# A change to a kernel

A Trainium2 kernel in raw Bass. Each change is traced through the code before it is run; then its result is given, and at the end why.

## The inputs

From the reference program:

~~~python
kernel_name = 'mk_decoder_preln_d1_seqx_r8_14d6cb'
~~~

The reference program's inputs, by name, type and shape:

~~~text
x: float32 [8, 128, 256]
ctx_2048: float32 [8, 128, 256]
L0_attn_W_dq: float32 [256, 128]
L0_attn_W_uq: float32 [128, 224]
L0_attn_W_qr: float32 [128, 32]
L0_attn_W_dkv: float32 [256, 170]
L0_attn_W_ukv: float32 [170, 480]
L0_attn_W_kr: float32 [256, 32]
L0_attn_W_o: float32 [256, 256]
L0_attn_q_ln_w: float32 [128]
L0_attn_q_ln_b: float32 [128]
L0_attn_kv_ln_w: float32 [170]
L0_attn_kv_ln_b: float32 [170]
L0_xattn_Wh: float32 [2, 128, 128]
L0_xattn_wg_w: float32 [256, 256]
L0_xattn_wo_w: float32 [256, 256]
L0_xattn_gn_gamma: float32 [256]
L0_xattn_gn_beta: float32 [256]
L0_ffn_gate_w: float32 [16, 256]
L0_ffn_w_gate_up: float32 [16, 256, 352]
L0_ffn_w_down: float32 [16, 176, 256]
L0_ffn_shared_gate_up: float32 [256, 704]
L0_ffn_shared_down: float32 [352, 256]
~~~

## The kernel

This version passes the check below. Parts that the changes do not touch are left out, as marked.

~~~python
import numpy as np
import concourse.bass as bass
from concourse import mybir
from contextlib import ExitStack
T = 128
B = 8
D = 256
KD = D // 128
H, DH = 16, 16
HN = 14
NOPE = HN * DH
ROPE = (H - HN) * DH
QP = D // 2
KP = 2 * D // 3
KPH = KP // 2
MW = QP + KP + 2 * ROPE
QW = D + ROPE
CH = 4
NC = H // CH
HD = 128
XH = D // HD
E = 16
I = 176
IH = I // 2
SI = 2 * I
SLOTS = 2 * B * T
BLOCKS = (SLOTS + E * (T - 1)) // T
LN_EPS, GN_EPS = 1e-5, 1e-3
MASKED = -1e30
DUMMY = SLOTS
RB = 4
PAIRS = B // 2
EARLY = 6
C_ID, C_ROPE, C_HEAD, C_DECAY = 0, 128, 128 + 4 * DH, 128 + 4 * DH + 8
C_IOTA = C_DECAY + XH * T
C_N = C_IOTA + E
R_THR, R_LOW, R_BLK, R_SLOT, R_TOK, R_DUMMY = (int(v) for v in np.cumsum([0, B, E * E, BLOCKS, T, 2 * B]))
R_N = R_DUMMY + BLOCKS
# ... lines 39 to 54 left out
def routing_constants():
# ... lines 56 to 58 left out
    c[:, R_LOW:R_LOW + E * E] = (np.arange(E)[None, :] < np.arange(E)[:, None]).reshape(1, -1)
    c[:, R_BLK:R_BLK + BLOCKS] = np.arange(BLOCKS)
    c[:, R_SLOT:R_SLOT + T] = np.arange(T)
    c[:, R_TOK:R_TOK + B] = T * np.arange(B)
    c[:, R_TOK + B:R_TOK + 2 * B] = p + 1
    c[:, R_DUMMY:R_DUMMY + BLOCKS] = DUMMY + T * np.arange(BLOCKS) + p + 1
    return c
def bf16_constants():
    p = np.arange(128)
    c = np.concatenate([np.eye(128), np.where(p[None, :] <= p[:, None], 0.0, MASKED), p[:, None] < p[None, :]], 1)
    return c.astype(mybir.dt.np(mybir.dt.bfloat16))
def decoder_layer(nc, x, ctx_in, table, table_b, table_r, w_m, w_q, w_kv, w_out, ln_q, ln_kv, wh, wg, wo, gn,
                  gate, w_gu, w_dn, s_gu_d, s_dn_d, out):
    f32, bf16, i32 = mybir.dt.float32, mybir.dt.bfloat16, mybir.dt.int32
    ALU, ACT, AX = mybir.AluOpType, mybir.ActivationFunctionType, mybir.AxisListType
    ctx = ExitStack()
    with ctx:
        def sb(name, shape, dt=f32):
            return ctx.enter_context(nc.sbuf_tensor(name, shape, dt))
        def sem(name):
            return ctx.enter_context(nc.semaphore(name))
        ffn_in = nc.dram_tensor("ffn_in", [B * T, D], f32).ap()
        expert_out = nc.dram_tensor("expert_out", [DUMMY + BLOCKS * T, D], f32).ap()
        tab = sb("tab", [128, C_N])
        wm_s = sb("wm_s", [128, KD, MW])
        idf = tab[:, C_ID:C_ID + 128]
        tabr = wm_s[:].rearrange("p k n -> p (k n)")[:, 0:R_N]
        tabb = sb("tabb", [128, 3 * 128], bf16)
        idb, maskb, trib = (tabb[:, i * 128:(i + 1) * 128] for i in range(3))
# ... lines 88 to 102 left out
        x_s = sb("x_s", [128, B, D])
        x1_s = sb("x1_s", [128, B, D])
        qx_s = sb("qx_s", [128, B, 4, T])
        ck_s = sb("ck_s", [128, XH, B, T])
        cv_s = sb("cv_s", [128, B, XH, HD])
        kbd = sb("kbd", [128, 2, 2, 8, T])
        xh = sb("xh", [128, 2, D])
        xT = sb("xT", [128, 2, KD, T])
        lat = sb("lat", [128, 2, QP + KP])
        cqT = sb("cqT", [128, 2, T])
        ckvT = sb("ckvT", [KPH, 2, 2, T])
        qk = sb("qk", [128, 2, 2 * D])
        rope_t = sb("rope_t", [128, 2, 2, 2 * ROPE])
        v_s = sb("v_s", [128, 3, H, DH + 1])
        qkT = sb("qkT", [128, 2, 4, T])
        mx = sb("mx", [128, 2, CH])
        sc_s = sb("sc_s", [128, 2, CH, T])
        pr_s = sb("pr_s", [128, 2, CH, T])
        prT = sb("prT", [128, 2, CH, T])
        rden = sb("rden", [128, 2, H])
        o_s = sb("o_s", [128, 2, D])
        oT = sb("oT", [128, 2, KD, T])
        xb = sb("xb", [128, 2, D])
        xbT = sb("xbT", [128, 2, KD, T])
        cs = qx_s[:].rearrange("p b k t -> p (b k t)")[:, 0:B * D].rearrange("p (b d) -> p b d", b=B)
        cT = pr_s[:].rearrange("p r h t -> p (r h t)").rearrange("p (h j t) -> p h j t", h=XH, j=4)
        st = sb("st", [128, 2, 6])
        ag = sb("ag", [128, 2, 2, 2])
        ve = sb("ve", [128, 2, 2, 1])
        rs = sb("rs", [128, 2, 2, 1])
        agp = sb("agp", [128, 2, 2, 2, 2])
        vep = sb("vep", [128, 2, 2, 2])
        rsp = sb("rsp", [128, 2, 2, 2])
        ag2 = sb("ag2", [128, 2, 2, 2])
        ve2 = sb("ve2", [128, 2, 2])
        rs2 = sb("rs2", [128, 2, 2])
        LX, LX1 = range(2)
        MIX, FFN = range(2)
        bank = [ctx.enter_context(nc.psum_tensor(f"bank{i}", [128, 512], f32)) for i in range(8)]
        NX = 3
        XPARTS = [(0, 1), (1, 3), (3, 8)]
        s_x = [sem(f"s_x{i}") for i in range(NX)]
        s_tab, s_tabb, s_wm, s_wq, s_wkv, s_lnv, s_wout, s_ctx0, s_ctx1, s_wh, s_wgo, s_gate, s_shw, s_gu, s_dn = [
            sem(n) for n in "s_tab s_tabb s_wm s_wq s_wkv s_lnv s_wout s_ctx0 s_ctx1 s_wh s_wgo s_gate s_shw s_gu s_dn".split()]
        s_tabr, s_id = sem("s_tabr"), sem("s_id")
        c_bf, c_set = sem("c_bf"), sem("c_set")
        p_t1, p_m1, p_t2, p_kv, p_q, p_t3, p_s, p_pt, p_pv, p_t5, p_wo, p_bt, p_bq, p_sc = [
            sem(n) for n in "p_t1 p_m1 p_t2 p_kv p_q p_t3 p_s p_pt p_pv p_t5 p_wo p_bt p_bq p_sc".split()]
        p_gt, a_gt = sem("p_gt"), sem("a_gt")
        p_ct, p_ck, p_cv = sem("p_ct"), sem("p_ck"), sem("p_cv")
        chain = sem("chain")
        v_xv, v_xh, v_q, v_sc, v_mx, v_x1, v_x1v, v_xb, v_mv, v_lat, v_on = [
            sem(n) for n in "v_xv v_xh v_q v_sc v_mx v_x1 v_x1v v_xb v_mv v_lat v_on".split()]
        a_exp, a_kv, a_ot, a_xT, a_qkT, a_prT, a_bt, a_bq, a_lat, a_ct, a_ck, a_cv = [
            sem(n) for n in "a_exp a_kv a_ot a_xT a_qkT a_prT a_bt a_bq a_lat a_ct a_ck a_cv".split()]
        g_x, g_m, g_x1, g_kbd = [sem(n) for n in "g_x g_m g_x1 g_kbd".split()]
        v_at, p_o, v_ov, g_o, v_yh, p_ty, a_ty, g_z, p_xo, v_x2v, g_x2, v_xf, p_tf, a_tf, p_lg = [
            sem(n) for n in "v_at p_o v_ov g_o v_yh p_ty a_ty g_z p_xo v_x2v g_x2 v_xf p_tf a_tf p_lg".split()]
        a_x2, p_su = sem("a_x2"), sem("p_su")
        v_lg, a_re, v_top, p_rk, v_pos, v_blk = [sem(n) for n in "v_lg a_re v_top p_rk v_pos v_blk".split()]
        v_hot, p_tb, v_idx, d_xf = [sem(n) for n in "v_hot p_tb v_idx d_xf".split()]
        p_sg, a_sg, v_sh, p_sT, a_sT, p_sd, v_sd = [sem(n) for n in "p_sg a_sg v_sh p_sT a_sT p_sd v_sd".split()]
        d_bx = [sem(f"d_bx{i}") for i in range(RB)]
        d_by = [sem(f"d_by{i}") for i in range(RB)]
        p_bT, v_bT, p_gu, a_si, v_h, p_hT, a_hT, p_dn, v_y = [
            sem(n) for n in "p_bT v_bT p_gu a_si v_h p_hT a_hT p_dn v_y".split()]
        d_g = [sem(f"d_g{i}") for i in range(B)]
        v_f1, v_f2, d_out = sem("v_f1"), sem("v_f2"), sem("d_out")
        def carve(t, cols):
            flat, at = t
            t[1] = at + cols
            return flat[:, at:at + cols]
        scr = [sc_s[:].rearrange("p r h t -> p (r h t)"), 0]
        prr = [pr_s[:].rearrange("p r h t -> p (r h t)"), 0]
        ptr = [prT[:].rearrange("p r h t -> p (r h t)"), 0]
        qtr = [qkT[:].rearrange("p r h t -> p (r h t)"), 0]
        qkr = [qk[:].rearrange("p r t -> p (r t)"), 0]
        aT = carve(scr, XH * T).rearrange("p (h t) -> p h t", h=XH)
        atmp = carve(scr, XH * T).rearrange("p (h t) -> p h t", h=XH)
        yh = [xh, xb]
        yT = [xT, xbT]
        zT = [oT, prr[0][:, 0:KD * 2 * T].rearrange("p (k b t) -> p k b t", k=KD, b=2)]
        mix_bank = [0, 6, 7, 1]
        gate_bank = [4, 4, 2, 5]
        cross_bank = [3, 0]
        xfT = ck_s
        lg = carve(qtr, B * E).rearrange("p (t e) -> p t e", t=B)
        ex = carve(qtr, B * E).rearrange("p (t e) -> p t e", t=B)
        prob = carve(qtr, B * E).rearrange("p (t e) -> p t e", t=B)
# ... lines 192 to 198 left out
        posi = sb("posi", [128, 3, 2 * B], i32)
        posf = sb("posf", [128, 3, 2 * B])
        bcmp = carve(qkr, BLOCKS * E)[0:1, :].rearrange("p (a b) -> p a b", a=BLOCKS)
        be = sb("be", [1, 2, BLOCKS])
# ... lines 203 to 211 left out
        hot = carve(qxr, B * T).bitcast(bf16).rearrange("p (n t) -> p n t", n=2 * B)
        num = carve(qxr, 2 * B * BLOCKS).rearrange("p (n b) -> p n b", n=2 * B)
        num_b = carve(qxr, 2 * B * BLOCKS).bitcast(bf16).rearrange("p (f n b) -> p f n b", f=2, n=2 * B)
        bx = carve(qxr, RB * D).rearrange("p (r n) -> p r n", r=RB)
        yg = [half.rearrange("p (r k d) -> p r k d", r=B // 2, k=2) for half in
# ... lines 217 to 224 left out
        def xpart(b):
            return [i for i, (lo, hi) in enumerate(XPARTS) if lo <= b < hi][0]
        block = ctx.enter_context(nc.Block())
        @block.sync
        def _(sp):
            xv = x.rearrange("b p d -> p b d")
            cv = ctx_in.rearrange("b p d -> p b d")
            sp.dma_start(x_s[:, 0:1, :], xv[:, 0:1, :]).then_inc(s_x[0], 16)
            sp.dma_start(tab[:, C_ID:C_ID + 128], table[:, C_ID:C_ID + 128]).then_inc(s_id, 16)
            sp.dma_start(wm_s[:], w_m.rearrange("(k p) n -> p k n", p=128)).then_inc(s_wm, 16)
            sp.dma_start(cs[:, 0:4, :], cv[:, 0:4, :]).then_inc(s_ctx0, 16)
# ... lines 236 to 259 left out
            sp.wait_ge(p_m1, B)
            sp.dma_start(tabr, table_r).then_inc(s_tabr, 16)
            sp.wait_ge(p_s, NC * B)
            sp.dma_start(sdn_s[:, 0:2, :], s_dn_d[0:256, :].rearrange("(k p) n -> p k n", p=128)).then_inc(s_shw, 16)
# ... lines 264 to 273 left out
            sp.wait_ge(d_out, 16 * B)
        @block.gpsimd
        def _(pool):
            nc.gpsimd.memset(halfpow[:], -0.5).then_inc(c_set, 1)
            nc.gpsimd.memset(v_s[:, :, :, DH:DH + 1], 1.0).then_inc(c_set, 1)
            pool.wait_ge(c_set, 2)
            def rsqrt(kind, b, ready, done):
                pool.wait_ge(ready, b + 1)
                nc.gpsimd.tensor_tensor(rs[:, kind, b % 2, :], ve[:, kind, b % 2, :], halfpow[:, 0:1],
                                        ALU.pow).then_inc(done, 1)
            def rsqrt_latent(b):
                pool.wait_ge(v_mv, b + 1)
                nc.gpsimd.tensor_tensor(rs2[:, b % 2, :], ve2[:, b % 2, :], halfpow[:], ALU.pow).then_inc(g_m, 1)
            def expand(b, g):
                pool.wait_ge(a_qkT, b + 1)
                if b >= 2:
                    pool.wait_ge(p_s, NC * (b - 2) + 2 * (g + 1))
                nc.gpsimd.tensor_tensor(
                    kbd[:, b % 2, g, :, :],
                    qkT[:, b % 2, 2 + g, :].unsqueeze(1).to_broadcast([128, 8, T]),
                    tab[:, C_HEAD:C_HEAD + 8].unsqueeze(2).to_broadcast([128, 8, T]), ALU.mult).then_inc(g_kbd, 1)
            rsqrt(LX, 0, v_xv, g_x)
            pool.wait_ge(s_tab, 16)
            tiles = lambda b: 0 <= b < B
            for i in range(-2, B + 2):
                if tiles(i - 2):
                    rsqrt(LX1, i - 2, v_x1v, g_x1)
                if tiles(i + 2):
                    rsqrt_latent(i + 2)
                if tiles(i + 1):
                    expand(i + 1, 0)
                if 0 < i + 3 < B:
                    rsqrt(LX, i + 3, v_xv, g_x)
                if tiles(i + 1):
                    expand(i + 1, 1)
            def rsqrt_pair(kind, q, ready, done):
                pool.wait_ge(ready, q + 1)
                nc.gpsimd.tensor_tensor(rsp[:, kind, q % 2, :], vep[:, kind, q % 2, :], halfpow[:], ALU.pow).then_inc(done, 1)
            def gate_mix(q):
                pool.wait_ge(a_gt, q + 1)
                pool.wait_ge(a_ty, q + 1)
                if q >= 2:
                    pool.wait_ge(p_xo, q - 1)
                nc.gpsimd.tensor_tensor(zT[q % 2][:], qx_s[:, 2 * q:2 * q + 2, 0:KD, :].rearrange("p b k t -> p k b t"),
                                        yT[q % 2][:], ALU.mult).then_inc(g_z, 1)
            rsqrt_pair(MIX, 0, v_ov, g_o)
            rsqrt_pair(MIX, 1, v_ov, g_o)
            gate_mix(0)
            rsqrt_pair(MIX, 2, v_ov, g_o)
            rsqrt_pair(MIX, 3, v_ov, g_o)
            gate_mix(1)
            gate_mix(2)
            rsqrt_pair(FFN, 0, v_x2v, g_x2)
            gate_mix(3)
            rsqrt_pair(FFN, 1, v_x2v, g_x2)
            rsqrt_pair(FFN, 2, v_x2v, g_x2)
            rsqrt_pair(FFN, 3, v_x2v, g_x2)
            LAG = RB + 3
            pool.wait_ge(d_xf, 16 * PAIRS)
            pool.wait_ge(v_idx, 1)
            for i in range(BLOCKS + LAG):
                if i < BLOCKS:
                    if i >= RB:
                        pool.wait_ge(p_bT, i - RB + 1)
                    pool.indirect_dma_start(bx[:, i % RB, :], None, ffn_in[:],
                                            bass.IndirectOffsetOnAxis(ap=idx[:, 0, i:i + 1], axis=0)).then_inc(d_bx[i % RB], 16)
                k = i - LAG
                if k >= 0:
                    pool.wait_ge(v_y, k + 1)
                    pool.indirect_dma_start(expert_out[:], bass.IndirectOffsetOnAxis(ap=idx[:, 1, k:k + 1], axis=0),
                                            by[:, k % RB, :], None).then_inc(d_by[k % RB], 16)
        @block.tensor
        def _(pe):
            mm, tr = nc.tensor.matmul, nc.tensor.transpose
            def front_transpose(b):
                pe.wait_ge(v_xh, b + 1)
                if b >= 5:
                    pe.wait_ge(a_bq, b - 4)
                for k in range(KD):
                    last = tr(bank[5][:, k * T:(k + 1) * T], xh[:, b % 2, k * 128:(k + 1) * 128], idf)
                last.then_inc(p_t1, 1)
            def front_project(b):
                pe.wait_ge(a_xT, b + 1)
                if b >= 1:
                    pe.wait_ge(v_q, b)
                for k in range(KD):
                    last = mm(bank[4][:, 0:MW], xT[:, b % 2, k, :], wm_s[:, k, :], start=k == 0, stop=k == KD - 1)
                last.then_inc(p_m1, 1)
            def latent_transpose(b):
                pe.wait_ge(v_lat, b + 1)
                tr(bank[4][:, 0:T], lat[:, b % 2, 0:QP], idf)
                for k in range(2):
                    last = tr(bank[4][0:KPH, (k + 1) * T:(k + 2) * T],
                              lat[:, b % 2, QP + k * KPH:QP + (k + 1) * KPH], idf)
                last.then_inc(p_t2, 1)
            def keys_values(b):
                pe.wait_ge(a_lat, b + 1)
                if b >= 3:
                    pe.wait_ge(a_ot, b - 2)
                for k in range(2):
                    last = mm(bank[3][:, 0:NOPE + D], ckvT[:, b % 2, k, :], wkv_s[:, k, :], start=k == 0, stop=k == 1)
                last.then_inc(p_kv, 1)
                mm(bank[4][:, 0:QW], cqT[:, b % 2, :], wq_s[:], start=True, stop=True).then_inc(p_q, 1)
            def qk_transpose(b):
                pe.wait_ge(v_q, b + 1)
                pe.wait_ge(a_kv, b + 1)
                pe.wait_ge(a_xT, min(b + 2, B))
                for k in range(4):
                    last = tr(bank[5][:, k * T:(k + 1) * T], qk[:, b % 2, k * 128:(k + 1) * 128], idf)
                last.then_inc(p_t3, 1)
# ... lines 384 to 395 left out
            def prob_transpose(n):
                pe.wait_ge(a_exp, n + 1)
                if n >= 1:
                    pe.wait_ge(a_prT, n)
                for h in range(CH):
                    last = tr(bank[2][:, h * T:(h + 1) * T], pr_s[:, n % 2, h, :], idf)
                last.then_inc(p_pt, 1)
# ... lines 403 to 412 left out
            def out_bank(b):
                return bank[3] if b < B - 1 else bank[0]
            def out_transpose(b):
                pe.wait_ge(v_on, b + 1)
                if 1 <= b < B - 1:
                    pe.wait_ge(a_bt, b)
                if b == B - 1:
                    pe.wait_ge(v_sc, NC * B)
                for k in range(KD):
                    last = tr(out_bank(b)[:, k * T:(k + 1) * T], o_s[:, b % 2, k * 128:(k + 1) * 128], idf)
                last.then_inc(p_t5, 1)
            def out_project(b):
                pe.wait_ge(a_ot, b + 1)
                pe.wait_ge(a_kv, min(b + 4, B))
                for k in range(KD):
                    last = mm(out_bank(b)[:, 0:D], oT[:, b % 2, k, :], wout_s[:, k, :], start=k == 0, stop=k == KD - 1)
                last.then_inc(p_wo, 1)
            def cross_transpose(b):
                pe.wait_ge(v_xb, b + 1)
                for k in range(KD):
                    last = tr(out_bank(b)[:, k * T:(k + 1) * T], xb[:, b % 2, k * 128:(k + 1) * 128], idf)
                last.then_inc(p_bt, 1)
# ... lines 435 to 443 left out
            def cross_scores(b):
                pe.wait_ge(a_bq, b + 1)
                for h in range(XH):
                    last = mm(bank[7][:, h * T:(h + 1) * T], ck_s[:, h, b, :], qx_s[:, b, h, :],
                              start=b == 0 and h == 0, stop=b == B - 1, skip_group_check=True)
                last.then_inc(p_sc, 1)
# ... lines 450 to 482 left out
            def attention(n):
                if 0 <= n < NC * B:
                    scores(n)
                if 0 <= n - 2 < NC * B:
                    prob_transpose(n - 2)
                if 0 <= n - 3 < NC * B:
                    weigh_values(n - 3)
            pe.wait_ge(s_id, 16)
            front_transpose(0)
            pe.wait_ge(s_wm, 16)
# ... lines 493 to 562 left out
            def cross_mix(q):
                pe.wait_ge(v_at, 1)
                o = bank[mix_bank[q]][:].rearrange("p (b h e) -> p b h e", b=2, h=XH)
                for h in range(XH):
                    last = mm(o[:, :, h, :], aT[:, h, :], cv_s[:, 2 * q:2 * q + 2, h, :],
                              start=h == 0, stop=h == XH - 1, skip_group_check=True)
                last.then_inc(p_o, 1)
            def mix_transpose(q):
                pe.wait_ge(v_yh, q + 1)
                pe.wait_ge(a_ty, q) if q else pe.wait_ge(a_gt, 3)
                for b in range(2):
                    for k in range(KD):
                        last = tr(bank[2][:, (2 * k + b) * T:(2 * k + b + 1) * T],
                                  yh[q % 2][:, b, k * 128:(k + 1) * 128], idf)
                last.then_inc(p_ty, 1)
# ... lines 578 to 589 left out
            def ffn_transpose(q):
                pe.wait_ge(v_xf, q + 1)
                if q >= 1:
                    pe.wait_ge(a_tf, q)
                for b in range(2):
                    for k in range(KD):
                        last = tr(bank[4][:, (2 * k + b) * T:(2 * k + b + 1) * T],
                                  x1_s[:, 2 * q + b, k * 128:(k + 1) * 128], idf)
                last.then_inc(p_tf, 1)
            def router(q):
                pe.wait_ge(a_tf, q + 1)
                for b in (2 * q, 2 * q + 1):
                    for k in range(KD):
                        last = mm(bank[5][:, b * E:(b + 1) * E], xfT[:, k, b, :], gate_s[:, k, :],
                                  start=k == 0, stop=k == KD - 1)
                last.then_inc(p_lg, 1)
            def shared_gate(b):
                pe.wait_ge(a_tf, b // 2 + 1)
                pe.wait_ge(v_sh, b - 1) if b >= 2 else pe.wait_ge(a_x2, (b + 1) * PAIRS // 2)
                for k in range(KD):
                    last = mm(bank[shared_bank[b % 2][0]][:, 0:SI], xfT[:, k, b, :], sgu_s[:, k, 0:SI],
                              start=k == 0, stop=k == KD - 1)
                last.then_inc(p_sg, 1)
            def shared_up(b):
                for k in range(KD):
                    last = mm(bank[shared_bank[b % 2][1]][:, 0:SI], xfT[:, k, b, :], sgu_s[:, k, SI:2 * SI],
                              start=k == 0, stop=k == KD - 1)
                last.then_inc(p_su, 1)
            def shared_transpose(b):
                pe.wait_ge(v_sh, b + 1)
                pe.wait_ge(a_sT, b) if b else pe.wait_ge(a_tf, PAIRS)
                for k in range(3):
                    r = min(128, SI - k * 128)
                    last = tr(bank[4][0:r, k * T:(k + 1) * T], sh[:, b % 2, k * 128:k * 128 + r], idf)
                last.then_inc(p_sT, 1)
            def shared_down(b):
                pe.wait_ge(a_sT, b + 1)
                if b >= 1:
                    pe.wait_ge(v_sd, b)
                for k in range(3):
                    r = min(128, SI - k * 128)
                    last = mm(bank[0][:, 0:D], shT[0:r, b % 2, k, :], sdn_s[0:r, k, :], start=k == 0, stop=k == 2)
                last.then_inc(p_sd, 1)
            def count_pairs():
                pe.wait_ge(v_top, 1)
                pe.wait_ge(c_bf, 1)
                rank = bank[2][:, 0:B * E]
                for t in range(B - 1):
                    mm(rank[:, (t + 1) * E:].rearrange("p (t e) -> p t e", e=E), onesb[:],
                       mb[:, t:t + 1, :].to_broadcast([128, B - 1 - t, E]), start=t == 0, stop=False,
                       skip_group_check=True)
                mm(rank, trib, mb[:].rearrange("p t e -> p (t e)"), start=False, stop=True, skip_group_check=True)
                for t in range(B):
                    last = mm(bank[2][:, B * E:(B + 1) * E], onesb[:], mb[:, t, :], start=t == 0, stop=t == B - 1)
                last.then_inc(p_rk, 1)
            def slot_table():
                pe.wait_ge(v_hot, 1)
                for k in range(2):
                    for t in range(B):
                        for f in range(2):
                            last = mm(bank[5][:, k * BLOCKS:(k + 1) * BLOCKS], hot[:, k * B + t, :],
                                      num_b[:, f, k * B + t, :], start=t == 0 and f == 0, stop=t == B - 1 and f == 1)
                last.then_inc(p_tb, 1)
            def block_transpose(slot, nth, i):
                pe.wait_ge(d_bx[slot], 16 * nth + 16)
                if not (isinstance(i, int) and i < 2):
                    pe.wait_ge(v_bT, i - 1)
                for k in range(KD):
                    last = tr(bank[6 + slot % 2][:, k * T:(k + 1) * T], bx[:, slot, k * 128:(k + 1) * 128], idf)
                last.then_inc(p_bT, 1)
            def hidden_transpose(i, par):
                pe.wait_ge(v_h, i + 1)
                if not (isinstance(i, int) and i == 0):
                    pe.wait_ge(a_hT, i)
                for k in range(2):
                    last = tr(bank[1][0:IH, k * T:(k + 1) * T], bh[:, par, k * IH:(k + 1) * IH], idf)
                last.then_inc(p_hT, 1)
            def expert_up(i, par, e):
                pe.wait_ge(v_bT, i + 1)
                if not (isinstance(i, int) and i < 2):
                    pe.wait_ge(v_h, i - 1)
                for k in range(KD):
                    last = mm(bank[2 + par][:, 0:2 * I], bxT[:, par, k, :], gu_s[:, k, bass.ds(e, 1), :],
                              start=k == 0, stop=k == KD - 1)
                last.then_inc(p_gu, 1)
            def expert_down(i, par, e):
                pe.wait_ge(a_hT, i + 1)
                for k in range(2):
                    last = mm(bank[4 + par][:, 0:D], bhT[:, par, k, :], dn_s[:, k, bass.ds(e, 1), :],
                              start=k == 0, stop=k == 1)
                last.then_inc(p_dn, 1)
            expert_reg = [pe.alloc_register(f"expert{j}") for j in range(RB)]
            def read_expert(i, slot):
                pe.reg_load(expert_reg[slot], bei[0:1, bass.ds(i, 1)])
            def expert(slot):
                return pe.snap(expert_reg[slot], min_val=0, max_val=E - 1)
            def step(i, j, nth):
                par = j % 2
                block_transpose((j + 3) % RB, nth + (j + 3) // RB, i + 1)
                expert_up(i, par, expert((j + 2) % RB))
                read_expert(i + 1, (j + 3) % RB)
                hidden_transpose(i - 1, 1 - par)
                expert_down(i - 2, par, expert(j % RB))
            pe.wait_ge(s_gate, 16)
            for q in range(PAIRS):
                cross_mix(q)
            gates(3, 1)
            mix_transpose(0)
            mix_transpose(1)
            cross_out(0)
            mix_transpose(2)
            cross_out(1)
            mix_transpose(3)
            cross_out(2)
            pe.wait_ge(a_gt, PAIRS)
            ffn_transpose(0)
            cross_out(3)
            pe.wait_ge(s_shw, 48)
            shared_gate(0)
            ffn_transpose(1)
            router(0)
            shared_up(0)
            ffn_transpose(2)
            router(1)
            ffn_transpose(3)
            router(2)
            router(3)
            shared_gate(1)
            for b in range(EARLY):
                shared_transpose(b)
                if b == 4:
                    slot_table()
                if b + 1 < EARLY:
                    shared_up(b + 1)
                if b == 1:
                    count_pairs()
                if b == EARLY - 1:
                    pe.wait_ge(v_blk, 1)
                    read_expert(0, 0)
                    read_expert(1, 1)
                shared_down(b)
                if b + 2 < EARLY:
                    shared_gate(b + 2)
            read_expert(2, 2)
            block_transpose(0, 0, 0)
            block_transpose(1, 0, 1)
            pe.wait_ge(s_gu, 16 * 8)
            pe.wait_ge(s_dn, 16 * 4)
            expert_up(0, 0, expert(0))
            block_transpose(2, 0, 2)
            expert_up(1, 1, expert(1))
            hidden_transpose(0, 0)
            FULL = (BLOCKS - 3) // RB
            with pe.Fori(0, FULL) as nth:
                for j in range(RB):
                    step(nth * RB + (j + 2), j, nth)
            for i in range(RB * FULL + 2, BLOCKS - 1):
                step(i, i - 2 - RB * FULL, FULL)
            i = BLOCKS - 1
            expert_up(i, i % 2, expert(i % RB))
            hidden_transpose(i - 1, 1 - i % 2)
            expert_down(i - 2, i % 2, expert((i - 2) % RB))
            hidden_transpose(i, i % 2)
            expert_down(i - 1, 1 - i % 2, expert((i - 1) % RB))
            expert_down(i, i % 2, expert(i % RB))
            shared_gate(EARLY)
            shared_up(EARLY)
            for b in range(EARLY, B):
                if b + 1 < B:
                    shared_gate(b + 1)
                pe.wait_ge(v_y, BLOCKS)
                shared_transpose(b)
                if b + 1 < B:
                    shared_up(b + 1)
                shared_down(b)
        @block.scalar
        def _(act):
            copy = lambda o, i: nc.scalar.activation(o, i, ACT.Copy)
            def exps(n):
                act.wait_ge(v_mx, n + 1)
                if n >= 2:
                    act.wait_ge(p_pt, n - 1)
                for h in range(CH):
                    last = nc.scalar.activation(pr_s[:, n % 2, h, :], sc_s[:, n % 2, h, :], ACT.Exp,
                                                bias=mx[:, n % 2, h:h + 1])
                last.then_inc(a_exp, 1)
            def kv_out(b):
                act.wait_ge(p_kv, b + 1)
                if b >= 2:
                    act.wait_ge(p_t3, b - 1)
                if b >= 3:
                    act.wait_ge(p_pv, NC * (b - 2))
                copy(qk[:, b % 2, D:D + NOPE], bank[3][:, 0:NOPE])
                copy(v_s[:, b % 3, :, 0:DH], bank[3][:, NOPE:NOPE + D].rearrange("p (h d) -> p h d", h=H)).then_inc(a_kv, 1)
            def ot_out(b):
                act.wait_ge(p_t5, b + 1)
                if b >= 2:
                    act.wait_ge(p_wo, b - 1)
                copy(oT[:, b % 2, :, :].rearrange("p k t -> p (k t)"), bank[3 if b < B - 1 else 0][:, 0:D]).then_inc(a_ot, 1)
            def xT_out(b):
                act.wait_ge(p_t1, b + 1)
                if b >= 2:
                    act.wait_ge(p_m1, b - 1)
                copy(xT[:, b % 2, :, :].rearrange("p k t -> p (k t)"), bank[5][:, 0:D]).then_inc(a_xT, 1)
            def qkT_out(b):
                act.wait_ge(p_t3, b + 1)
                if b >= 2:
                    act.wait_ge(p_s, NC * (b - 1))
                    act.wait_ge(g_kbd, 2 * (b - 1))
                copy(qkT[:, b % 2, :, :].rearrange("p k t -> p (k t)"), bank[5][:, 0:4 * T]).then_inc(a_qkT, 1)
            def prT_out(n):
                act.wait_ge(p_pt, n + 1)
                if n >= 2:
                    act.wait_ge(p_pv, n - 1)
                copy(prT[:, n % 2, :, :].rearrange("p k t -> p (k t)"), bank[2][:]).then_inc(a_prT, 1)
            def x1T_out(b):
                act.wait_ge(p_bt, b + 1)
                copy(qx_s[:, b, XH:XH + KD, :].rearrange("p k t -> p (k t)"),
                     bank[3 if b < B - 1 else 0][:, 0:D]).then_inc(a_bt, 1)
            def queries_out(b):
                act.wait_ge(p_bq, b + 1)
                copy(qx_s[:, b, 0:XH, :].rearrange("p k t -> p (k t)"),
                     bank[5 if b < B - 1 else 1][:, 0:XH * T]).then_inc(a_bq, 1)
            def gates_out(q):
                act.wait_ge(p_gt, q + 1)
                act.wait_ge(p_sc, 2 * (q + 1))
                nc.scalar.activation(qx_s[:, 2 * q:2 * q + 2, 0:KD, :], bank[gate_bank[q]][:].rearrange("p (k b t) -> p b k t", k=KD, b=2),
                                     ACT.Relu).then_inc(a_gt, 1)
# ... lines 818 to 843 left out
            def attention(n):
                if 0 <= n - 2 < NC * B:
                    prT_out(n - 2)
                if 0 <= n < NC * B:
                    exps(n)
# ... lines 849 to 903 left out
            def xfT_out(q):
                act.wait_ge(p_tf, q + 1)
                copy(xfT[:, :, 2 * q:2 * q + 2, :], bank[4][:].rearrange("p (k b t) -> p k b t", k=KD, b=2)).then_inc(a_tf, 1)
            def x2_out(q):
                act.wait_ge(p_xo, q + 1)
                copy(x_s[:, 2 * q:2 * q + 2, :].rearrange("p b d -> p (b d)"), bank[cross_bank[q % 2]][:]).then_inc(a_x2, 1)
            def shared_silu(b):
                act.wait_ge(p_sg, b + 1)
                if b >= 2:
                    act.wait_ge(v_sh, b - 1)
                nc.scalar.activation(sg[:, b % 2, :], bank[shared_bank[b % 2][0]][:, 0:SI], ACT.Silu).then_inc(a_sg, 1)
            def shT_out(b):
                act.wait_ge(p_sT, b + 1)
                if b >= 2:
                    act.wait_ge(p_sd, b - 1)
                copy(shT[:, b % 2, 0:2, :].rearrange("p k t -> p (k t)"), bank[4][:, 0:2 * T])
                copy(shT[0:SI - 256, b % 2, 2, :], bank[4][0:SI - 256, 2 * T:3 * T]).then_inc(a_sT, 1)
# ... lines 921 to 936 left out
            shared_silu(1)
            for b in range(EARLY):
                if b >= 1:
                    shT_out(b)
                if b + 2 < EARLY:
                    shared_silu(b + 2)
            def silu(i, par, first=False):
                act.wait_ge(p_gu, i + 1)
                if not first:
                    act.wait_ge(v_h, i - 1)
                nc.scalar.activation(bs[:, par, :], bank[2 + par][:, 0:I], ACT.Silu).then_inc(a_si, 1)
            def hT_out(i, par, first=False):
                act.wait_ge(p_hT, i + 1)
                if not first:
                    act.wait_ge(p_dn, i - 1)
                copy(bhT[:, par, :, :].rearrange("p k t -> p (k t)"), bank[1][0:IH, 0:2 * T]).then_inc(a_hT, 1)
# ... lines 953 to 962 left out
            hT_out(BLOCKS - 1, 0)
            shared_silu(EARLY)
            for b in range(EARLY, B):
                if b + 1 < B:
                    shared_silu(b + 1)
# ... lines 968 to 972 left out
        def _(dve):
            V = nc.vector
            count = [0]
            def link(ins):
                count[0] += 1
                ins.then_inc(chain, 1)
                dve.wait_ge(chain, count[0])
            def variance(kind, b, src, eps, done):
                link(V.bn_stats(st[:, 0, :], src))
                link(V.bn_aggr(ag[:, kind, b % 2, :], st[:, 0, :]))
                V.tensor_scalar_add(ve[:, kind, b % 2, :], ag[:, kind, b % 2, 1:2], eps).then_inc(done, 1)
            def normalize(kind, b, o, src):
                return V.tensor_scalar(o, src, ag[:, kind, b % 2, 0:1], rs[:, kind, b % 2, :], ALU.subtract, ALU.mult)
            def x_variance(b):
                dve.wait_ge(s_x[xpart(b)], 16)
                variance(LX, b, x_s[:, b, :], LN_EPS, v_xv)
            def x_normalize(b):
                dve.wait_ge(g_x, b + 1)
                if b >= 2:
                    dve.wait_ge(p_t1, b - 1)
                normalize(LX, b, xh[:, b % 2, :], x_s[:, b, :]).then_inc(v_xh, 1)
            def mask_max(n):
                s = bank[n % 2][:].rearrange("p (h k) -> p h k", h=CH)
                dve.wait_ge(p_s, n + 1)
                if n >= 2:
                    dve.wait_ge(a_exp, n - 1)
                V.scalar_tensor_tensor(sc_s[:, n % 2, :, :], s, DH ** -0.5, maskb.unsqueeze(1).to_broadcast([128, CH, T]),
                                       ALU.mult, ALU.add).then_inc(v_sc, 1)
                dve.wait_ge(v_sc, n + 1)
                V.tensor_reduce(mx[:, n % 2, :], sc_s[:, n % 2, :, :], op=ALU.max, axis=AX.X, negate=True).then_inc(v_mx, 1)
            def rope(par, which, src, dst, done):
                t = rope_t[:, par, which, :]
                link(V.tensor_tensor(t, src, tab[:, C_ROPE:C_ROPE + 2 * ROPE], ALU.mult))
                V.tensor_tensor(dst, t[:, 0:ROPE], t[:, ROPE:2 * ROPE], ALU.add).then_inc(done, 1)
            def q_out(b):
                dve.wait_ge(p_q, b + 1)
                if b >= 2:
                    dve.wait_ge(p_t3, b - 1)
                link(V.tensor_copy(qk[:, b % 2, 0:NOPE], bank[4][:, 0:NOPE]))
                rope(b % 2, 0, bank[4][:, NOPE:NOPE + 2 * ROPE], qk[:, b % 2, NOPE:D], v_q)
            def latent_variance(b):
                dve.wait_ge(p_m1, b + 1)
                V.bn_stats(st[:, 0, :], bank[4][:, 0:QP])
                link(V.bn_stats(st[:, 1, :], bank[4][:, QP:QP + KP]))
                V.bn_aggr(ag2[:, b % 2, 0, :], st[:, 0, :])
                link(V.bn_aggr(ag2[:, b % 2, 1, :], st[:, 1, :]))
                V.tensor_scalar_add(ve2[:, b % 2, :], ag2[:, b % 2, :, 1], LN_EPS).then_inc(v_mv, 1)
            def latent_normalize(b):
# ... lines 1021 to 1024 left out
                for j, (lo, hi) in enumerate(((0, QP), (QP, QP + KP))):
                    V.tensor_scalar(lat[:, b % 2, lo:hi], bank[4][:, lo:hi], ag2[:, b % 2, j, 0:1],
                                    rs2[:, b % 2, j:j + 1], ALU.subtract, ALU.mult)
                rope(b % 2, 1, bank[4][:, QP + KP:MW], qk[:, b % 2, D + NOPE:2 * D], v_lat)
            def out_normalize(b):
                o = bank[6][:, 0:H * (DH + 1)].rearrange("p (h d) -> p h d", h=H)
                dve.wait_ge(p_pv, NC * (b + 1))
                link(V.reciprocal(rden[:, b % 2, :], o[:, :, DH]))
                if b >= 2:
                    dve.wait_ge(p_t5, b - 1)
                V.tensor_tensor(o_s[:, b % 2, :].rearrange("p (h d) -> p h d", h=H), o[:, :, 0:DH],
                                rden[:, b % 2, :].unsqueeze(2).to_broadcast([128, H, DH]), ALU.mult).then_inc(v_on, 1)
            def residual_attention(b):
                dve.wait_ge(p_wo, b + 1)
                V.tensor_tensor(x1_s[:, b, :], bank[3 if b < B - 1 else 0][:, 0:D], x_s[:, b, :], ALU.add).then_inc(v_x1, 1)
                dve.wait_ge(v_x1, b + 1)
                variance(LX1, b, x1_s[:, b, :], LN_EPS, v_x1v)
            def x1_normalize(b):
                dve.wait_ge(g_x1, b + 1)
                if b >= 2:
                    dve.wait_ge(p_bt, b - 1)
                normalize(LX1, b, xb[:, b % 2, :], x1_s[:, b, :]).then_inc(v_xb, 1)
# ... lines 1047 to 1052 left out
            def chunk(n):
                if 0 <= n < NC * B:
                    mask_max(n)
# ... lines 1056 to 1081 left out
            link(V.tensor_tensor(atmp, bank[7][:, 0:XH * T].rearrange("p (h t) -> p h t", h=XH),
                                 tab[:, C_DECAY:C_DECAY + XH * T].rearrange("p (h t) -> p h t", h=XH), ALU.mult))
            link(V.scalar_tensor_tensor(aT, atmp, -1.0, atmp, ALU.mult, ALU.max))
            V.tensor_scalar_max(aT, aT, 1.0).then_inc(v_at, 1)
            def variance_pair(kind, q, src, eps, done):
                V.bn_stats(st[:, 0, :], src[:, 0, :])
                link(V.bn_stats(st[:, 1, :], src[:, 1, :]))
                V.bn_aggr(agp[:, kind, q % 2, 0, :], st[:, 0, :])
                link(V.bn_aggr(agp[:, kind, q % 2, 1, :], st[:, 1, :]))
                V.tensor_scalar_add(vep[:, kind, q % 2, :], agp[:, kind, q % 2, :, 1], eps).then_inc(done, 1)
            def normalize_pair(kind, q, o, src):
                for b in range(2):
                    last = V.tensor_scalar(o[:, b, :], src[:, b, :], agp[:, kind, q % 2, b, 0:1],
                                           rsp[:, kind, q % 2, b:b + 1], ALU.subtract, ALU.mult)
                return last
            mixed = lambda q: bank[mix_bank[q]][:].rearrange("p (b d) -> p b d", b=2)
            def mix_variance(q):
                dve.wait_ge(p_o, q + 1)
                if q >= 2:
                    dve.wait_ge(v_yh, q - 1)
                variance_pair(MIX, q, mixed(q), GN_EPS, v_ov)
            def mix_normalize(q):
                dve.wait_ge(g_o, q + 1)
                if q >= 2:
                    dve.wait_ge(p_ty, q - 1)
                normalize_pair(MIX, q, yh[q % 2][:], mixed(q)).then_inc(v_yh, 1)
            def ffn_variance(q):
                dve.wait_ge(a_x2, q + 1)
                if q >= 2:
                    dve.wait_ge(v_xf, q - 1)
                variance_pair(FFN, q, x_s[:, 2 * q:2 * q + 2, :], LN_EPS, v_x2v)
            def ffn_normalize(q):
                dve.wait_ge(g_x2, q + 1)
                normalize_pair(FFN, q, x1_s[:, 2 * q:2 * q + 2, :], x_s[:, 2 * q:2 * q + 2, :]).then_inc(v_xf, 1)
            def shared_mul(b):
                dve.wait_ge(a_sg, b + 1)
                dve.wait_ge(p_su, b + 1)
                if b >= 2:
                    dve.wait_ge(p_sT, b - 1)
                V.tensor_tensor(sh[:, b % 2, :], bank[shared_bank[b % 2][1]][:, 0:SI], sg[:, b % 2, :],
                                ALU.mult).then_inc(v_sh, 1)
            def shared_add(b):
                dve.wait_ge(p_sd, b + 1)
                V.tensor_tensor(x_s[:, b, :], bank[0][:, 0:D], x_s[:, b, :], ALU.add).then_inc(v_sd, 1)
# ... lines 1126 to 1140 left out
            ffn_normalize(3)
            iota = tab[:, C_IOTA:C_IOTA + E].unsqueeze(1).to_broadcast([128, B, E])
            wide = lambda s: s.unsqueeze(2).to_broadcast([128, B, E])
            top_w, top_i = [s8[:, 0, :], s8[:, 1, :]], [s8[:, 2, :], s8[:, 3, :]]
            dve.wait_ge(p_lg, PAIRS)
            logits = bank[5][:, 0:B * E].rearrange("p (t e) -> p t e", e=E)
            link(V.reduce_max(s8[:, 4, :], logits, AX.X))
            V.tensor_tensor(lg, logits, wide(s8[:, 4, :]), ALU.subtract).then_inc(v_lg, 1)
            shared_mul(0)
            dve.wait_ge(a_re, 1)
            link(V.reduce_sum(s8[:, 5, :], ex, AX.X))
            link(V.reciprocal(s8[:, 6, :], s8[:, 5, :]))
            link(V.tensor_tensor(prob, ex, wide(s8[:, 6, :]), ALU.mult))
            def best(k):
                link(V.reduce_max(top_w[k], prob, AX.X))
                link(V.tensor_tensor(t128[:, 0], prob, wide(top_w[k]), ALU.is_lt))
                link(V.scalar_tensor_tensor(t128[:, 1], t128[:, 0], float(E), iota, ALU.mult, ALU.add))
                link(V.tensor_reduce(top_i[k], t128[:, 1], op=ALU.min, axis=AX.X))
                link(V.tensor_tensor(oh[:, k], iota, wide(top_i[k]), ALU.is_equal))
            best(0)
            shared_mul(1)
            link(V.scalar_tensor_tensor(prob, oh[:, 0], -2.0, prob, ALU.mult, ALU.add))
            best(1)
            V.tensor_tensor(mb[:], oh[:, 0], oh[:, 1], ALU.add).then_inc(v_top, 1)
            shared_add(0)
            shared_mul(2)
            dve.wait_ge(p_rk, 1)
            dve.wait_ge(s_tabr, 16)
            c = cmp[:, :, 0:B]
            link(V.tensor_tensor(c, bank[2][:, B * E:(B + 1) * E].unsqueeze(2).to_broadcast([128, E, B]),
                                 tabr[:, R_THR:R_THR + B].unsqueeze(1).to_broadcast([128, E, B]), ALU.is_gt))
            link(V.reduce_sum(nb[:, 0, :], c, AX.X))
            link(V.tensor_tensor(cmp, nb[:, 0, :].unsqueeze(1).to_broadcast([128, E, E]),
                                 tabr[:, R_LOW:R_LOW + E * E].rearrange("p (a b) -> p a b", a=E), ALU.mult))
            link(V.reduce_sum(nb[:, 1, :], cmp, AX.X))
            link(V.tensor_scalar_mul(nb[:, 2, :], nb[:, 1, :], float(T)))
            shared_add(1)
            link(V.tensor_tensor(t128[:, 0], bank[2][:, 0:B * E].rearrange("p (t e) -> p t e", e=E),
                                 nb[:, 2, :].unsqueeze(1).to_broadcast([128, B, E]), ALU.add))
            link(V.tensor_tensor(ohp, t128[:, 0:1].to_broadcast([128, 2, B, E]), oh, ALU.mult))
            link(V.reduce_sum(posf[:, 0, :], ohp.rearrange("p k t e -> p (k t) e"), AX.X))
            shared_mul(3)
            link(V.tensor_copy(posi[:, 0, :], posf[:, 0, :]))
            V.tensor_single_scalar(posi[:, 1, :], posi[:, 0, :], T - 1, op=ALU.bitwise_and)
            link(V.tensor_single_scalar(posi[:, 2, :], posi[:, 0, :], T.bit_length() - 1, op=ALU.logical_shift_right))
            link(V.tensor_copy(posf[:, 1:3, :], posi[:, 1:3, :]))
            shared_add(2)
            link(V.tensor_tensor(num, tabr[:, R_BLK:R_BLK + BLOCKS].unsqueeze(1).to_broadcast([128, 2 * B, BLOCKS]),
                                 posf[:, 2, :].unsqueeze(2).to_broadcast([128, 2 * B, BLOCKS]), ALU.is_equal))
            for f in range(2):
                V.tensor_tensor(num_b[:, f].rearrange("p (k t) b -> p k t b", k=2), num.rearrange("p (k t) b -> p k t b", k=2),
                                tabr[:, R_TOK + f * B:R_TOK + (f + 1) * B].unsqueeze(1).unsqueeze(3).to_broadcast([128, 2, B, BLOCKS]),
                                ALU.mult)
            for k in range(2):
                last = V.tensor_tensor(hot[:, k * B:(k + 1) * B, :], tabr[:, R_SLOT:R_SLOT + T].unsqueeze(1).to_broadcast([128, B, T]),
                                       posf[:, 1, k * B:(k + 1) * B].unsqueeze(2).to_broadcast([128, B, T]), ALU.is_equal)
                if k == 0:
                    shared_mul(4)
            last.then_inc(v_hot, 1)
            shared_add(3)
            link(V.tensor_tensor(bcmp, nb[0:1, 1, :].unsqueeze(1).to_broadcast([1, BLOCKS, E]),
                                 tabr[0:1, R_BLK:R_BLK + BLOCKS].unsqueeze(2).to_broadcast([1, BLOCKS, E]), ALU.is_le))
            link(V.reduce_sum(be[:, 0, :], bcmp, AX.X))
            V.tensor_scalar_add(bei[:], be[:, 0, :], -1.0).then_inc(v_blk, 1)
            dve.wait_ge(p_tb, 1)
            best_n, second_n = bank[5][:, 0:BLOCKS], bank[5][:, BLOCKS:2 * BLOCKS]
            link(V.tensor_copy(ids[:, 0, :], second_n))
            link(V.tensor_tensor(ids[:, 1, :], best_n, ids[:, 0, :], ALU.add))
            link(V.tensor_scalar(ids[:, 2, :], ids[:, 0, :], 0.0, float(B * T), ALU.is_gt, ALU.mult))
            V.tensor_scalar(idx[:, 0, :], ids[:, 1, :], -1.0, 0.0, ALU.add, ALU.max)
            link(V.scalar_tensor_tensor(ids[:, 3, :], ids[:, 1, :], 0.0, tabr[:, R_DUMMY:R_DUMMY + BLOCKS],
                                        ALU.is_equal, ALU.mult))
            link(V.tensor_tensor(ids[:, 3, :], ids[:, 3, :], ids[:, 2, :], ALU.add))
            V.scalar_tensor_tensor(idx[:, 1, :], ids[:, 3, :], -1.0, ids[:, 1, :], ALU.add, ALU.add).then_inc(v_idx, 1)
            shared_mul(5)
            shared_add(4)
            shared_add(5)
            def bT_out(i, par, first=False):
                dve.wait_ge(p_bT, i + 1)
                if not first:
                    dve.wait_ge(p_gu, i - 1)
                V.tensor_copy(bxT[:, par, :, :].rearrange("p k t -> p (k t)"), bank[6 + par][:, 0:D]).then_inc(v_bT, 1)
            def h_mul(i, par, first=False):
                dve.wait_ge(a_si, i + 1)
                if not first:
                    dve.wait_ge(p_hT, i - 1)
                V.tensor_tensor(bh[:, par, :], bank[2 + par][:, I:2 * I], bs[:, par, :], ALU.mult).then_inc(v_h, 1)
            def y_out(i, par, slot, nth):
                dve.wait_ge(p_dn, i + 1)
                if not (isinstance(i, int) and i < RB):
                    dve.wait_ge(d_by[slot], 16 * nth)
                V.tensor_copy(by[:, slot, :], bank[4 + par][:, 0:D]).then_inc(v_y, 1)
            bT_out(0, 0, True)
            bT_out(1, 1, True)
            h_mul(0, 0, True)
            bT_out(2, 0)
            h_mul(1, 1, True)
            for i in range(2, RB + 2):
                bT_out(i + 1, (i + 1) % 2)
                y_out(i - 2, i % 2, i - 2, 0)
                h_mul(i, i % 2)
            FULL = (BLOCKS - 3 - RB) // RB
            with dve.Fori(0, FULL) as n:
                for j in range(RB):
                    i = n * RB + (j + RB + 2)
                    bT_out(i + 1, (j + 1) % 2)
                    y_out(i - 2, j % 2, j, n + 1)
                    h_mul(i, j % 2)
            for i in range(RB * (FULL + 1) + 2, BLOCKS + 2):
                if i + 1 < BLOCKS:
                    bT_out(i + 1, (i + 1) % 2)
                y_out(i - 2, i % 2, (i - 2) % RB, (i - 2) // RB)
                if i < BLOCKS:
                    h_mul(i, i % 2)
            shared_mul(EARLY)
            shared_mul(EARLY + 1)
            shared_add(EARLY)
            for t in range(0, B, 2):
                if t == 4:
                    shared_add(EARLY + 1)
                if t == EARLY:
                    dve.wait_ge(v_sd, B)
                for k in range(2):
                    for u in (t, t + 1):
                        dve.wait_ge(v_f1, u + 1) if k else dve.wait_ge(d_g[u], 16)
                        V.scalar_tensor_tensor(x_s[:, u, :], yg[u][:, k, :], top_w[k][:, u:u + 1], x_s[:, u, :],
                                               ALU.mult, ALU.add).then_inc(v_f2 if k else v_f1, 1)
def kernel(**inputs):
    import numpy as _np
    import concourse.bacc as _bacc
    from concourse import mybir as _mybir
    from concourse.bass_utils import run_bass_kernel_spmd as _run
    g = {k: _np.asarray(v) for k, v in inputs.items()}
    def swapped(w):
        return w.reshape(w.shape[0], -1, 2, DH // 2)[:, :, ::-1, :].reshape(w.shape)
    a = "L0_attn_"
    arrays = {
        "x": g["x"],
        "ctx_in": g["ctx_2048"],
        "table": constants(),
        "table_b": bf16_constants(),
        "table_r": routing_constants(),
        "w_m": _np.concatenate([g[a + "W_dq"], g[a + "W_dkv"], g[a + "W_kr"], swapped(g[a + "W_kr"])], 1),
        "w_q": _np.concatenate([g[a + "W_uq"], g[a + "W_qr"], swapped(g[a + "W_qr"])], 1),
        "w_kv": g[a + "W_ukv"],
        "w_out": g[a + "W_o"].T,
        "ln_q": _np.stack([g[a + "q_ln_w"], g[a + "q_ln_b"]], 1),
        "ln_kv": _np.stack([g[a + "kv_ln_w"], g[a + "kv_ln_b"]], 1),
        "wh": g["L0_xattn_Wh"],
        "wg": g["L0_xattn_wg_w"],
        "wo": g["L0_xattn_wo_w"],
        "gn": _np.stack([g["L0_xattn_gn_gamma"], g["L0_xattn_gn_beta"]], 1),
        "gate": g["L0_ffn_gate_w"].T,
        "w_gu": g["L0_ffn_w_gate_up"],
        "w_dn": g["L0_ffn_w_down"],
        "s_gu_d": g["L0_ffn_shared_gate_up"],
        "s_dn_d": g["L0_ffn_shared_down"],
    }
    nc = _bacc.Bacc("TRN2", target_bir_lowering=False, num_devices=1)
    feed, args = {}, []
    for name, v in arrays.items():
        v = _np.ascontiguousarray(v)
        feed[f"in_{name}"] = v
        args.append(nc.dram_tensor(f"in_{name}", v.shape, _mybir.dt.from_np(v.dtype), kind="ExternalInput").ap())
    args.append(nc.dram_tensor("out_0", (B, T, D), _mybir.dt.float32, kind="ExternalOutput").ap())
# ... lines 1306 to 1309 left out
~~~

## The check

Each version is built for the chip and then run in the instruction-level simulator with its race detector on. The run must end, and the outputs must be finite and agree with the reference within bounds. A version can fail by a data race, a semaphore race, a deadlock, NaN or inf, wrong values, a read of memory that it has not written, or a refusal by the build. The simulator fills memory that was never written with NaN and refuses most reads of bytes that still belong to an earlier tile.

## Change 1, to the kernel above

~~~diff
--- before.py
+++ after.py
@@ -712,9 +712,9 @@
             ffn_transpose(2)
             router(1)
             ffn_transpose(3)
+            shared_gate(1)
             router(2)
             router(3)
-            shared_gate(1)
             for b in range(EARLY):
                 shared_transpose(b)
                 if b == 4:
@@ -1249,16 +1249,16 @@
             for i in range(RB * (FULL + 1) + 2, BLOCKS + 2):
                 if i + 1 < BLOCKS:
                     bT_out(i + 1, (i + 1) % 2)
-                y_out(i - 2, i % 2, (i - 2) % RB, (i - 2) // RB)
                 if i < BLOCKS:
                     h_mul(i, i % 2)
+                y_out(i - 2, i % 2, (i - 2) % RB, (i - 2) // RB)
             shared_mul(EARLY)
             shared_mul(EARLY + 1)
-            shared_add(EARLY)
             for t in range(0, B, 2):
-                if t == 4:
+                if t == 2:
+                    shared_add(EARLY)
+                if t == EARLY:
                     shared_add(EARLY + 1)
-                if t == EARLY:
                     dve.wait_ge(v_sd, B)
                 for k in range(2):
                     for u in (t, t + 1):
~~~

### Trace

1. The diff, hunk by hunk.
   - Tensor queue: `shared_gate(1)` moves ahead of `router(2)` and `router(3)`. It touches `bank[shared_bank[1][0]]`, `xfT`, `sgu_s`, and the semaphores `a_tf`, `a_x2`, `p_sg`.
   - Vector queue, last block loop: `h_mul(i)` now precedes `y_out(i - 2)`. It touches banks 2/3 and 4/5, `bh`, `by`, and `v_h`, `v_y`, `p_dn`, `d_by`.
   - Vector queue, tail: `shared_add(EARLY)` moves to `t == 2` and `shared_add(EARLY + 1)` to `t == 6`. They touch bank 0, `x_s[6]`, `x_s[7]`, `p_sd`, `v_sd`.

2. Hunk 1, can the moved matmul hang? For b = 1 it waits `a_tf >= 1` and `a_x2 >= 2 * PAIRS // 2 = 4`. The preceding `ffn_transpose(3)` waits `v_xf >= 4`, which needs `ffn_normalize(3)`, hence `g_x2 >= 4`, hence `ffn_variance(3)`, which waits `a_x2 >= 4`. Both counts are therefore already met.

3. Hunk 1, can it write a bank still in use? The value of `shared_bank` is not printed. Its old place followed `router(2)` and `router(3)`, which add only `a_tf >= 3` and `a_tf >= 4`, the latter meaning that bank 4 has been read out by `xfT_out(3)`. Bank 4 is also written by `shared_transpose(0)`, bank 5 holds the logits, bank 2 the ranks and bank 0 the shared output, so the gate bank is likely another one. Cross outputs in banks 3 and 0 are released by `a_x2 >= 4`, and mix banks by the `v_yh >= 4` wait in `mix_transpose(3)`. The operand `xfT[:, k, 1, :]` is covered by `a_tf >= 1`; the later `xfT_out` calls write other columns. No fault shows here.

4. Hunk 2, the numbers. `BLOCKS = (2048 + 16 * 127) // 128 = 31`. On the vector queue `FULL = (31 - 7) // 4 = 6`, so the Fori covers i = 6 to 29, and the changed loop runs i = 30, 31, 32. The first trip was `y_out(28, 0, 0, 7)`, then `h_mul(30, 0)`. Now it is `h_mul(30)`, then `y_out(28)`. The next trips hold only `y_out(29)` and `y_out(30)`.

5. Does the swap hang? `h_mul(30)` waits `a_si >= 31` and `p_hT >= 29`. `silu(30)` needs `p_gu >= 31` and `v_h >= 29`; the tensor queue issues `expert_up(30)` after `hidden_transpose(28)`, whose wait is `v_h >= 29`. None of these needs the `v_y` increment of `y_out(28)`, so there is no cycle.

6. What protected bank 4 before? `y_out(28)` reads `bank[4 + par]` with par = 0, so bank 4. `expert_down` for block 30 is `expert_down(i, i % 2, ...)` with `i % 2 = 0`, so it writes `bank[4][:, 0:D]` too. Its own wait is only `pe.wait_ge(a_hT, i + 1)`, that is `a_hT >= 31`; no printed wait of `expert_down` names `v_y`. The protection was indirect: `hidden_transpose(30)` waits `v_h >= 31`, signalled by `h_mul(30)`, and `y_out(28)` stood ahead of `h_mul(30)` on the strictly FIFO vector queue.

7. Does another path still order `y_out(28)` before `expert_down(30)`?
   - `v_h >= 31` now says only that the queue through `h_mul(30)` is done, which reaches `y_out(27)`.
   - `hT_out(30)` waits `p_hT >= 31` and `p_dn >= 29`; the latter says that `expert_down(28)` has written, not that it has been read.
   - `expert_down(29)` waits `a_hT >= 30`.
   - The first tensor wait on `v_y` is `pe.wait_ge(v_y, BLOCKS)`, after `expert_down(30)`.
   - Part of the scalar loop is left out, but the printed bodies of `silu` and `hT_out` wait on no `v_y`.

   `y_out(28)` can moreover be held by `d_by[0] >= 112`, a scatter completion that the tensor queue does not await. The read of bank 4 and its overwrite are unordered.

8. The neighbouring block: `expert_down(29)` overwrites bank 5, read by `y_out(27)` in the Fori at i = 29, ahead of `h_mul(29)`. That stays ordered, so only block 30 against block 28 is exposed. The Trainium skill's PSUM page says that a tensor write and a vector read in one bank and quadrant at once raise a collision error, and that the hardware does not arbitrate.

9. Hunk 3. `shared_down(7)` waits `v_sd >= 7`, supplied by `shared_add(6)` at `t == 2`, before `shared_add(7)` at `t == 6`. The weighted adds for u = 6 and 7 follow `dve.wait_ge(v_sd, B)`, so `x_s[6]` and `x_s[7]` are complete when read. The trips t = 0, 2 and 4 use tiles 0 to 5, finished before. The gather lines on the sync queue are left out; no printed wait makes a cycle.

10. Weighing: hunks 1 and 3 show no fault. Hunk 2 removes the only ordering between `y_out(28)` and `expert_down(30)` on bank 4. In time the read may often come first, leaving values right, but the race detector is expected to report the unordered pair. The forecast is a data race.

Verdict before the run: it fails with a data race (chance of passing: 6 in 100).

### Result

The version failed with a data race.

~~~text
PsumBankConflict: PSUM bank conflict (core 0): PE WRITE(bank4) and the earlier DVE READ(bank4) both use PSUM bank 4, partitions 0-31, and nothing orders them: the earlier instruction is DVE instruction #455 and engine PE is only synchronized with DVE instructions through #454.
Prior Instruction I-3478 : DVE TensorCopy wait:S[d_by0]>=112 out=[dt.float32@kbd_set+2944:[[4096, 128], [1, 256]]] in=[dt.float32@bank4_set:[[512, 128], [1, 256]]]  update:S[v_y]++1
Current Instruction I-1932 :  PE Matmult out=[dt.float32@bank4_set:[[512, 128], [1, 256]]] in=[dt.float32@dn_s_set:R[PE_tmp_1930][[8192, 88], [1, 256]], dt.float32@prT_set:[[1024, 88], [1, 128]]] start_tensor_calc=True stop_tensor_calc=False tile_size=(128, 128) tile_position=(0, 0) 
~~~

## Trying a fix

Steps 6 and 7 found this. DVE #455, waiting `d_by0 >= 112`, is `y_out(28)`; the bank 4 matmul is `expert_down(30)`, synchronized only through #454, `h_mul(30)`. PE must await `v_y >= 29`, `BLOCKS - 2`; placing that wait before the last `expert_down` keeps the swap.

~~~diff
--- before.py
+++ after.py
@@ -752,4 +752,5 @@
             hidden_transpose(i, i % 2)
             expert_down(i - 1, 1 - i % 2, expert((i - 1) % RB))
+            pe.wait_ge(v_y, BLOCKS - 2)
             expert_down(i, i % 2, expert(i % RB))
             shared_gate(EARLY)
~~~

The 29th `v_y` increment comes from `y_out(28)`, so bank 4 is read before the overwrite. That copy needs `p_dn >= 29` and scatter 24, neither of which needs `expert_down(30)`, so no cycle arises. Later `v_y` increments follow the counted ones on the vector queue, so the count is safe. The remaining risk is the tail: the moved `shared_add` calls had not been proved by the failed run, and the gathers behind `d_g` are left out. A pass is likely. Chance of passing: 88 in 100.

The patched version passed the check.

The pass confirms that `v_y >= 29` orders the read of bank 4 before `expert_down(30)`, without a deadlock; the patched version was not run on a chip. The patch cures the fault and keeps the swap. It gives up a start of `expert_down(30)` before `y_out(28)` has read bank 4, which was the race itself; the tensor instructions queued behind it, such as `shared_gate(EARLY)`, wait with it. Hunks 1 and 3 passed with it, but neither was tested alone.

## Why change 1 failed

The deciding rule is the one that the message states: a write to a PSUM bank and another engine's earlier read of that bank in the same 32-partition quadrant must be ordered. Before the change, `y_out(28)` stood ahead of `h_mul(30)`, so the chain from `v_h` to `a_hT` covered the read.

A chip is exposed too: by the Trainium skill's PSUM page the hardware does not arbitrate such an overlap, and a write that lands first would lose block 28's product (not run).

The trace in hindsight. Steps 6 and 7 decided it and hold: the indirect order through `v_h`, and the recount showing that `v_h >= 31` now reaches only `y_out(27)`. Step 3 rests partly on a guess, since `shared_bank` is not printed ("likely another one"). Step 7 leaves part of the scalar loop unseen, and step 9 leaves the gather lines; the message settles step 7's doubt, as no order was found. The patched version leaves hunks 1 and 3 in place, so its pass shows no fault of theirs in the simulator. Step 10's remark that values may often be right was not tested.

To carry over. When two instructions swap on one queue, list every wait, on any engine, met by the increment of the one now earlier, follow what those waits order in turn, and check whether the one now later was relying on one of them to protect memory that it reads or writes, a PSUM bank or any other bytes.
